# A change to a kernel

A Trainium2 kernel in raw Bass. Each change is traced through the code before it is run; then its result is given, and at the end why.

## The inputs

The reference program's inputs, by name, type and shape:

~~~text
x: float32 [4, 512, 256]
ctx_1024: float32 [4, 1024, 256]
L0_attn_Wq: float32 [256, 256]
L0_attn_bq: float32 [256]
L0_attn_Wk: float32 [256, 256]
L0_attn_bk: float32 [256]
L0_attn_Wv: float32 [256, 2048]
L0_attn_bv: float32 [2048]
L0_attn_gamma: float32 [256]
L0_attn_beta: float32 [256]
L0_xattn_Wq: float32 [256, 1024]
L0_xattn_Wk: float32 [256, 1024]
L0_xattn_Wv: float32 [256, 1024]
L0_xattn_Wo: float32 [1024, 256]
L0_ffn_router_w: float32 [8, 256]
L0_ffn_w1_w: float32 [8, 1024, 256]
L0_ffn_w1_b: float32 [8, 1024]
L0_ffn_w2_w: float32 [8, 256, 1024]
L0_ffn_w2_b: float32 [8, 256]
L0_ffn_wg_w: float32 [8, 1024, 256]
L0_ffn_wg_b: float32 [8, 1024]
L1_attn_W_qkv: float32 [256, 768]
L1_attn_qn_w: float32 [256]
L1_attn_kn_w: float32 [256]
L1_attn_W_out: float32 [256, 256]
L1_attn_b_out: float32 [256]
L1_xattn_Wv: float32 [16, 16]
L1_xattn_Wk: float32 [16, 16]
L1_xattn_Wq: float32 [16, 16]
L1_xattn_Wo: float32 [256, 256]
L1_xattn_bo: float32 [256]
L1_ffn_gate_w: float32 [16, 256]
L1_ffn_w_gate: float32 [16, 256, 128]
L1_ffn_w_up: float32 [16, 256, 128]
L1_ffn_w_down: float32 [16, 128, 256]
L1_ffn_sw_gate: float32 [256, 128]
L1_ffn_sw_up: float32 [256, 128]
L1_ffn_sw_down: float32 [128, 256]
~~~

## The kernel

This version passes the check below. Parts that the changes do not touch are left out, as marked.

~~~python
from contextlib import ExitStack
import numpy as np
import concourse.bass as bass
from concourse import mybir
F32 = mybir.dt.float32
F32R = mybir.dt.float32r
BF16 = mybir.dt.bfloat16
I32 = mybir.dt.int32
ALU = mybir.AluOpType
ACT = mybir.ActivationFunctionType
AX = mybir.AxisListType
P = 128
NT = 16
NB = 4
D = 256
S = 512
SX = 1024
# ... lines 18 to 20 left out
NBLK = (2 * NT * P + 8 * (BLK - 1)) // BLK
# ... lines 22 to 25 left out
    def wait_ge(self, sem, n):
        if n > self.met.get(sem.name, 0):
            self.met[sem.name] = n
            self.e.wait_ge(sem, n)
# ... lines 30 to 32 left out
    def add(self, *use):
        self.at[use] = len(self.order)
        self.order.append(use)
    def bank(self, *use):
        return self.banks[self.at[use] % len(self.banks)]
# ... lines 38 to 40 left out
def program(nc, a, out):
    with ExitStack() as ctx:
        def sem(name):
            return ctx.enter_context(nc.semaphore(name))
# ... lines 45 to 47 left out
        def stage_sems(c, k, tag, names, skip=0):
            first = kept + k % 2 * set_n + skip
            assert skip + len(names.split()) <= set_n
            return {n: c.enter_context(nc.semaphore(f"{tag}_{n}", first + i)) for i, n in enumerate(names.split())}
        def enter(e, k, clears=False):
# ... lines 53 to 55 left out
            if clears:
                first = kept + (k - 1) % 2 * set_n
                e.wait_ge(g["past"], 5 * k)
                e.e.sem_clear(range(first, first + set_n)).then_inc(g["clean"], 1)
        def sbuf(c, name, shape, dt=F32):
            return c.enter_context(nc.sbuf_tensor(name, shape, dt))
        xs = nc.dram_tensor("xs", (NBLK * BLK, D), F32, kind="Internal").ap()
        ys = nc.dram_tensor("ys", (NBLK * BLK, D), F32, kind="Internal").ap()
        yd = [nc.dram_tensor(f"yd{i}", (4, S), F32, kind="Internal").ap() for i in range(2)]
        yr = [nc.dram_tensor(f"yr{i}", (4, S), F32, kind="Internal").ap() for i in range(2)]
        PS = ctx.enter_context(nc.psum_tensor("PS", [P, 8, 512], F32))
        one_bank = [PS[:, i, :] for i in range(8)]
        x = sbuf(ctx, "x", [P, NT, D])
        xT = sbuf(ctx, "xT", [P, 2, NT * P])
        ident = sbuf(ctx, "ident", [P, P])
# ... lines 71 to 75 left out
        ln = sems("ln", "st ag eps rstd nrm tp xt")
        def wide(v, n):
            return v.unsqueeze(2).broadcast_to([P, v.shape[1], n])
        def dve_stats(dve, j, b):
            for i in range(4):
                dve.e.bn_stats(st6[:, i, :], x[:, 4 * b + i, :]).then_inc(ln["st"], 1)
            for i in range(4):
                dve.wait_ge(ln["st"], 4 * j + i + 1)
                dve.e.bn_aggr(mv[:, i, :], st6[:, i, :]).then_inc(ln["ag"], 1)
        def pool_rstd(pool, j):
            pool.wait_ge(ln["ag"], 4 * j + 4)
            pool.wait_ge(ln["nrm"], 4 * j)
            pool.e.tensor_scalar(rstd[:], mv[:, :, 1], LN_EPS, None, ALU.add).then_inc(ln["eps"], 1)
            pool.wait_ge(ln["eps"], j + 1)
            pool.wait_ge(g["ex"], 1)
            pool.e.tensor_tensor(rstd[:], rstd[:], ex[:, 0, 0:4], ALU.pow).then_inc(ln["rstd"], 1)
        def dve_norm(dve, j, b, dst=None):
            dve.wait_ge(ln["ag"], 4 * j + 4)
            dve.wait_ge(ln["rstd"], j + 1)
            for i in range(4):
                t = 4 * b + i
                dve.e.tensor_scalar(x[:, t, :] if dst is None else dst(t), x[:, t, :], mv[:, i, 0:1], rstd[:, i:i + 1],
                                    ALU.subtract, ALU.mult).then_inc(ln["nrm"], 1)
        def pe_turn(pe, j, b, h, bank, src=None):
            pe.wait_ge(ln["nrm"], 4 * j + 2 * h + 2)
            pe.wait_ge(g["ident"], 16)
            for tt in range(2):
                t = 4 * b + 2 * h + tt
                v = x[:, t, :] if src is None else src(t)
                for k in range(2):
                    m = pe.e.transpose(bank[:, (tt * 2 + k) * P:(tt * 2 + k + 1) * P], v[:, k * P:(k + 1) * P], ident[:])
            m.then_inc(ln["tp"], 1)
        def act_turn(act, j, b, h, bank, cols=None):
            v = bank.rearrange("p (t k n) -> p k t n", t=2, k=2)
            t0 = (4 * b + 2 * h) * P
            o = xT[:, :, t0:t0 + 2 * P].rearrange("p k (t n) -> p k t n", t=2)
            act.wait_ge(ln["tp"], 2 * j + h + 1)
            for k in range(2):
                if cols is None:
                    act.e.activation(o[:, k], v[:, k], ACT.Copy).then_inc(ln["xt"], 1)
# ... lines 116 to 122 stand in the diff
            wq = sbuf(c, "a_wq", [P, 2, D])
            wk = sbuf(c, "a_wk", [P, 2, D])
            wvs = sbuf(c, "a_wvs", [P, 2, D])
            bvs = sbuf(c, "a_bvs", [P, D])
            cols = sbuf(c, "a_cols", [P, 4, 2])
            xh = sbuf(c, "a_xh", [P, NT // 2, D])
            wv = sbuf(c, "a_wv", [P, 2, 8 * D])
            bvb = sbuf(c, "a_bvb", [P, 8 * D])
            zt = sbuf(c, "zt", [P, NBLK * BLK * D // P // 16])
            K = [[sbuf(c, f"a_K{i}{j}", [P, S], F32R) for j in range(2)] for i in range(NBK)]
            Q = [[sbuf(c, f"a_Q{i}{j}", [P, S], F32R) for j in range(2)] for i in range(NBK)]
# ... lines 134 to 143 stand in the diff
            onef = sbuf(c, "a_onef", [P, 32])
# ... lines 145 to 179 stand in the diff
                    elif name == "tp":
                        ring.add("tp", 4 + v // 2, i)
            def take(pe, *use):
# ... lines 183 to 191 stand in the diff
                    elif name == "v":
                        pe.wait_ge(s["vc"], v + 1)
                    elif name == "ot":
                        pe.wait_ge(s["res"], 16 * (v // 2) + 4 * i + 4)
                    elif name == "tp":
                        pe.wait_ge(ln["xt"], 4 * v + 2 * i + 2)
                return ring.bank(*use)
            def head(h):
                return slice(32 * h, 32 * h + 32)
            def scores(pe, u, t):
                if not 0 <= u < n:
                    return
                gt, Ku, Qu = u * T + t, K[u % NBK], Q[u % NBK]
                if t == 0:
# ... lines 206 to 211 stand in the diff
                pe.wait_ge(s["nm"], u + 1)
                for h in range(4):
                    m = pe.e.matmul(one_bank[h], oner[head(h), :], NM[u % 2][head(h), :], start=False, stop=True)
                m.then_inc(s["score"], 1)
# ... lines 216 to 226 left out
            def pe_prog(pe):
                for u, t in windows():
                    scores(pe, u, t)
                    for name, v, j in side(u, t):
                        b, hg = v // 2, v % 2
# ... lines 232 to 245 stand in the diff
                        elif name in ("k", "q"):
                            bank = take(pe, name, v, j)
                            pe.wait_ge(s["qk"], 48)
                            pe.wait_ge(ln["xt"], 4 * b + 4)
                            for kk in range(2):
                                m = pe.e.matmul(bank, (wk if name == "k" else wq)[:, kk, hg * P:(hg + 1) * P],
                                                xT[:, kk, b * S:(b + 1) * S], start=kk == 0, stop=kk == 1)
# ... lines 253 to 271 stand in the diff
                            pe_turn(pe, v, v, j, take(pe, "tp", v, j), lambda t: xh[:, t % 8, :])
            def act_prog(act):
                act.e.dma_start(cols[:], a["a_cols"]).then_inc(s["qk"], 16)
                act.e.dma_start(wk[:], a["a_wk"]).then_inc(s["qk"], 16)
                act.e.dma_start(wq[:], a["a_wq"]).then_inc(s["qk"], 16)
                act.e.dma_start(wv[:], a["a_wv"]).then_inc(s["wv"], 16)
                act.e.dma_start(bvb[:], a["a_bv"].partition_broadcast(P)).then_inc(s["bv"], 16)
                for u, t in windows():
# ... lines 280 to 286 left out
                    for name, v, j in side(u, t):
# ... lines 288 to 309 left out
                        elif name == "tp0":
                            act.wait_ge(s["qk"], 48)
                            act_turn(act, v, v, j, ring.bank("tp", v, j), cols)
            def dve_prog(dve):
                for u, t in windows():
# ... lines 315 to 330 stand in the diff
                                                ALU.add).then_inc(s["vc"], 1)
                        elif name == "rec":
# ... lines 333 to 346 stand in the diff
                        elif name == "nr":
                            dve_norm(dve, 4 + b, b)
                        elif name == "st0":
                            dve.wait_ge(g[f"x{v}"], 16)
                            dve_stats(dve, v, v)
# ... lines 352 to 362 stand in the diff
                for i in range(2):
                    pool.e.memset(Mq[i][:], 0.0).then_inc(s["pad"], 1)
                pool.e.memset(oner[:].bitcast(F32), 1.0).then_inc(s["one"], 1)
                pool.e.memset(onef[:], 1.0).then_inc(s["one"], 1)
                for u, t in windows():
                    for name, v, j in side(u, t):
                        if name in ("k", "q"):
                            p = 2 * v + (0 if name == "k" else 1)
                            hi, lo = (K if name == "k" else Q)[v % NBK]
# ... lines 372 to 374 left out
                            pool.e.tensor_tensor(lo[:], F[p % 3][:], hi[:].bitcast(F32), ALU.subtract).then_inc(s["lo"], 1)
                        elif name == "mul":
                            pool.wait_ge(s[f"rb{v % 2}"], 16 * 4 * (v // 2 + 1))
                            pool.wait_ge(s["ev"], 2 * (v + 1))
                            pool.wait_ge(s["ob"], 4 * (v // 2 - 1))
                            pool.e.tensor_tensor(OT[v // 2 % 2][:, v % 2, :], E[v % 2][0][:], R[v % 2][:], ALU.mult).then_inc(s["mul"], 1)
                        elif name == "st":
# ... lines 382 to 387 stand in the diff
                            xsz = xs.rearrange("(p r) d -> p (r d)", p=P)
                            zn = zt.shape[1]
                            for q in range(16):
                                pool.e.dma_start(xsz[:, q * zn:(q + 1) * zn], zt[:]).then_inc(g["xz"], 16)
            def sp_prog(sp):
                for b in range(NB):
                    sp.e.dma_start(x[:, 4 * b:4 * b + 4, :],
                                   a["x"].rearrange("(t p) d -> p t d", p=P)[:, 4 * b:4 * b + 4, :]).then_inc(g[f"x{b}"], 16)
                    if b == 0:
# ... lines 397 to 403 stand in the diff
                            sp.wait_ge(s[f"den{v % 2}"], 16 * (v // 2 + 1))
                            sp.wait_ge(s[f"dr{v % 2}"], 16 * (v // 2))
                            sp.e.dma_start(C[v % 2][:], yd[v % 2].rearrange("h (a n) -> (h a) n", n=16)).then_inc(s[f"dc{v % 2}"], 16)
                        elif name == "rec":
                            sp.wait_ge(s["rec"], v + 1)
                            sp.wait_ge(s[f"rb{v % 2}"], 16 * 4 * (v // 2))
                            sp.e.dma_start(yr[v % 2].rearrange("h (a n) -> (h a) n", n=16), C[v % 2][:]).then_inc(s[f"dr{v % 2}"], 16)
                            sp.wait_ge(s[f"dr{v % 2}"], 16 * (v // 2 + 1))
                            sp.wait_ge(s["mul"], v - 1)
                            for h in range(4):
                                sp.e.dma_start(R[v % 2][32 * h:32 * h + 32, :], yr[v % 2][h].partition_broadcast(32)).then_inc(s[f"rb{v % 2}"], 16)
                        elif name == "prefetch":
# ... lines 416 to 424 stand in the diff
            K = [[sbuf(c, f"x_K{i}{j}", [P, SX], F32R) for j in range(2)] for i in range(NBK)]
            Q = [[sbuf(c, f"x_Q{i}{j}", [P, S], F32R) for j in range(2)] for i in range(NBK)]
            V = [sbuf(c, f"x_V{i}", [P, 8, P]) for i in range(3)]
            Pt = [sbuf(c, f"x_P{i}", [P, 2, S]) for i in range(6)]
            A = [sbuf(c, f"x_A{i}", [P, 2, S]) for i in range(2)]
            E = [sbuf(c, f"x_E{i}", [P, S]) for i in range(2)]
            R = [sbuf(c, f"x_R{i}", [P, S]) for i in range(2)]
            OT = [sbuf(c, f"x_OT{i}", [P, 2, S]) for i in range(2)]
            Mx = [sbuf(c, f"x_Mx{i}", [P, 2, 4, 2]) for i in range(2)]
            Mq = [sbuf(c, f"x_Mq{i}", [P, 4, P]) for i in range(2)]
# ... lines 435 to 439 left out
            kb = [sbuf(c, f"x_kb{i}", [P, 8]) for i in range(2)]
            mb = [sbuf(c, f"x_mb{i}", [P, SX], BF16) for i in range(2)]
            junk = [sbuf(c, f"x_junk{i}", [P, 512], BF16) for i in range(2)]
            ring = Turns(one_bank[5:8])
            ob = one_bank[4]
            at = {
                0: [("max", 1, 4), ("max", 1, 5), ("k", 2, 0), ("pv", 0, 0), ("max", 1, 6), ("max", 1, 7), ("ev", -1, 0), ("ind", 2, 0),
                    ("wo", -2, 1), ("res", -2, 1)],
                1: [("max", 1, 8), ("max", 1, 9), ("k", 2, 1), ("mb", 2, 0), ("den", -1, 0), ("pv", 0, 1), ("max", 1, 10), ("max", 1, 11),
                    ("rec", -1, 0), ("rec", -1, 1), ("st", -2, 0)],
                2: [("max", 1, 12), ("max", 1, 13), ("q", 2, 0), ("mb", 2, 1), ("rec", -1, 2), ("pv", 0, 2), ("max", 1, 14), ("max", 1, 15),
                    ("v", 2, 0), ("rec", -1, 3), ("mul", -1, 0), ("nr", -2, 0)],
# ... lines 452 to 461 stand in the diff
                    pair = name in ("wo", "res") and v % 2 == 0
                    last = name in ("st", "nr", "tp") and v % 8 != 7
                    ends = name == "pv" and not 0 <= u * T + t - 1 < n * T
                    if name == "pv" and not ends:
                        o.append((name, u, t))
                    elif name != "pv" and 0 <= v < n and not (first or pair or last):
                        o.append((name, v, i))
# ... lines 469 to 476 stand in the diff
                prev = ring.before(*use)
                if prev is not None:
                    name, v, i = prev
                    if name == "max":
                        pe.wait_ge(s["red"], 16 * v + i + 1)
                    elif name == "turn":
                        pe.wait_ge(s["nm"], v + 1)
                    elif name in ("k", "q"):
                        pe.wait_ge(s["lo"], 3 * v + (i + 1 if name == "k" else 3))
                    elif name == "v":
                        pe.wait_ge(s["vc"], 2 * v + i + 1)
                    elif name == "wo":
# ... lines 489 to 494 stand in the diff
                        pe.wait_ge(xw["kb"], v // 8 + 1)
                    elif name == "tp":
                        pe.wait_ge(ln["xt"], 4 * v + 2 * i + 2)
                return ring.bank(*use)
            def max_of(j):
                return j // 4, j // 2 % 2, j % 2
            def head(h):
# ... lines 502 to 508 stand in the diff
                Ku, Qu = K[u % NBK], Q[u % NBK]
                if t == 0:
                    pe.wait_ge(s["lo"], 3 * (u + 1))
                    pe.wait_ge(s["one"], 2)
# ... lines 513 to 534 left out
            def pe_prog(pe):
                begin(pe)
                for u, t in windows():
                    scores(pe, u, t)
                    for name, v, j in side(u, t):
# ... lines 540 to 542 left out
                        elif name == "max":
                            qt, half, h = max_of(j)
# ... lines 545 to 577 left out
                        elif name == "wo":
# ... lines 579 to 581 left out
                            for i in range(2):
                                qt = 2 * j + i
# ... lines 584 to 594 left out
                        elif name == "kb":
                            bank = take(pe, "kb", v, j)
                            for kt in range(8):
                                for kk in range(2):
                                    m = pe.e.matmul(bank[:, kt:kt + 1], ind[:, kk, kt * P:(kt + 1) * P], oneb[:, 0:1],
                                                    start=kk == 0, stop=kk == 1)
# ... lines 601 to 606 stand in the diff
                for u, t in windows():
                    for i in range(2):
                        gt, kt = 2 * (u * T + t) + i, 2 * t + i
                        if 0 <= u < n:
                            act.wait_ge(xw["kb"], u // 8 + 1)
# ... lines 612 to 616 left out
                    for name, v, j in side(u, t):
# ... lines 618 to 632 left out
                        elif name == "ev":
                            act.wait_ge(s["pv"], 8 * (v + 1))
                            act.wait_ge(s["mul"], v - 1)
                            act.e.activation(E[v % 2][:], ob, ACT.Copy).then_inc(s["ev"], 1)
                        elif name == "den":
                            act.wait_ge(s["den"], v + 1)
                            act.wait_ge(s["mul"], v - 1)
# ... lines 640 to 645 stand in the diff
                begin(dve)
                for u, t in windows():
                    for name, v, j in side(u, t):
                        b = v // 8
                        if name == "max":
                            qt, half, h = max_of(j)
# ... lines 652 to 662 left out
                        elif name in ("k", "q"):
                            p = 3 * v + (j if name == "k" else 2)
                            r = slice(j * 512, j * 512 + 512)
                            hi, lo = (o[:, r] for o in (K if name == "k" else Q)[v % NBK])
                            dve.wait_ge(s["hi"], p + 1)
                            dve.wait_ge(s["score"], 8 * (v - NBK + 1))
                            dve.e.tensor_tensor(lo, ring.bank(name, v, j), hi.bitcast(F32), ALU.subtract).then_inc(s["lo"], 1)
# ... lines 670 to 673 left out
                        elif name == "res":
                            xv = x[:, 4 * b + 2 * j:4 * b + 2 * j + 2, :]
                            dve.wait_ge(s["ob"], 2 * (v // 2) + j + 1)
                            dve.wait_ge(s["res"], 2 * (v // 2) + j - 1)
                            dve.e.tensor_tensor(xv, ring.bank("wo", v, j).rearrange("p (t d) -> p t d", t=2), xv, ALU.add).then_inc(s["res"], 1)
# ... lines 679 to 685 left out
                            dve.e.tensor_scalar(mb[b % 2][:, j * 512:(j + 1) * 512], ring.bank("mb", v, j), 0.5, NEG,
                                                ALU.is_lt, ALU.mult).then_inc(xw["mb"], 1)
                        elif name == "kb":
                            dve.wait_ge(xw["cm"], 3 * b + 3)
                            dve.wait_ge(s["exp"], 64 * (b - 1))
                            dve.e.tensor_scalar(kb[b % 2][:], ring.bank("kb", v, j)[:, 0:8], 0.5, NEG, ALU.is_lt, ALU.mult).then_inc(xw["kb"], 1)
                        elif name == "st":
                            dve.wait_ge(s["res"], 8 * (b + 1))
# ... lines 694 to 699 stand in the diff
                for i in range(2):
                    pool.e.memset(Mq[i][:], 0.0).then_inc(s["pad"], 1)
                pool.e.memset(oner[:].bitcast(F32), 1.0).then_inc(s["one"], 1)
                pool.e.memset(onef[:], 1.0).then_inc(s["one"], 1)
                for u, t in windows():
# ... lines 705 to 712 left out
                    for name, v, j in side(u, t):
                        if name == "mul":
                            pool.wait_ge(s["ev"], v + 1)
                            pool.wait_ge(s["rec"], 4 * (v + 1))
                            pool.wait_ge(s["ob"], 2 * (v // 2 - 1))
# ... lines 718 to 729 stand in the diff
                                sp.e.dma_start(cT[(b + 1) % 2][:], a["ctxT"][b + 1]).then_inc(xw[f"c{(b + 1) % 2}"], 16)
                            if v + 2 < n:
                                sp.wait_ge(s["vm"], 2 * (v + 1))
                                sp.wait_ge(s["proj"], 3 * (v + 1))
                                sp.e.dma_start(w[v % 2][:], a["x_w"][(v + 2) % 8]).then_inc(xw[f"w{v % 2}"], 16)
            return pe_prog, act_prog, dve_prog, pool_prog, sp_prog
        def l1_cross(c, wy, nx):
            wo, bo, wqk, wv, kone = wy["wo"], wy["bo"], wy["wqk"], wy["wv"], wy["kone"]
            cT = [wy["c0"], wy["c1"]]
            n, T, NBK, scale = 16, 8, 3, 1.0 / 16
            s = stage_sems(c, 4, "y", "proj hi cf lo vm vc one max red mq turn nm score exp pv ev rec mul ob res xb "
                                      "row0 row1 den0 den1 dc0 dc1 dr0 dr1 rb0 rb1 gsq gpow gs gtp gT xsq xpow rt lg sig chain")
            K = [[sbuf(c, f"y_K{i}{j}", [P, SX], F32R) for j in range(2)] for i in range(NBK)]
            Q = [[sbuf(c, f"y_Q{i}{j}", [P, S], F32R) for j in range(2)] for i in range(NBK)]
# ... lines 744 to 746 left out
            E = [sbuf(c, "y_E0", [P, S]), nx["E"]]
            C = [sbuf(c, "y_C0", [P, 16]), nx["C"]]
            R = [sbuf(c, "y_R0", [P, S]), nx["R"]]
            OT = [sbuf(c, "y_OT0", [P, 4, S]), nx["OT"]]
            gw, gn = nx["gw"], nx["gn"]
            Mx = [sbuf(c, f"y_Mx{i}", [P, 4, 4, 2]) for i in range(2)]
            Mq = [sbuf(c, f"y_Mq{i}", [P, 4, 4]) for i in range(2)]
# ... lines 754 to 756 left out
            ob = one_bank[4]
# ... lines 758 to 777 left out
            def side(u, t):
                o = []
                for name, du, i in at[t]:
# ... lines 781 to 784 left out
                    once = name == "v" and v % 2 or name == "pv"
                    last = name in ("wo", "res", "st", "nr", "tp") and v % 4 != 3
                    first = name == "xb" and v % 4
                    later = v == n - 1 and name in ("rec", "mul", "wo", "res", "st", "nr", "tp")
# ... lines 789 to 797 left out
            def take(pe, *use):
                prev = ring.before(*use)
                if prev is not None:
                    name, v, i = prev
                    if name == "max":
                        pe.wait_ge(s["red"], 32 * v + i + 1)
                    elif name == "turn":
                        pe.wait_ge(s["nm"], v + 1)
                    elif name in ("k", "q"):
                        pe.wait_ge(s["cf"], 3 * v + (i + 1 if name == "k" else 3))
                    elif name == "v":
                        pe.wait_ge(s["vc"], 2 * (v // 2) + i + 1)
                    elif name == "wo":
                        pe.wait_ge(s["res"], 4 * (v // 4) + i + 1)
                    elif name == "tp":
                        pe.wait_ge(ln["xt"], 4 * v + 2 * i + 2)
                    elif name == "gwt":
                        pe.wait_ge(s["gT"], 1)
                return ring.bank(*use)
# ... lines 817 to 979 left out
                            dve.e.tensor_tensor(xv, ring.bank("wo", v, j)[:, 0:D], xv, ALU.add).then_inc(s["res"], 1)
# ... lines 981 to 1012 left out
                            pool.e.tensor_tensor(w[1][:, r], F[p % 3][:], w[0][:, r].bitcast(F32), ALU.subtract).then_inc(s["lo"], 1)
# ... lines 1014 to 1017 left out
                            pool.e.tensor_tensor(OT[v // 4 % 2][:, v % 4, :], E[v % 2][:], R[v % 2][:], ALU.mult).then_inc(s["mul"], 1)
# ... lines 1019 to 1325 left out
                    v.tensor_copy(XBT[j % 2][:], A[a_block(j) % 2].rearrange("p (k n) -> p k n", k=2)).then_inc(m["xt"], 1)
# ... lines 1327 to 1449 left out
            def take(pe, ring, *use):
                prev = ring.before(*use)
                if prev is not None:
                    name, n, i = prev
                    if name == "tp":
                        pe.wait_ge(ln["xt"], 4 * n + 2 * i + 2)
                    elif name == "kv":
                        pe.wait_ge(l["kb"], 4 * n + 2 * i + 2)
                    elif name == "qt":
                        pe.wait_ge(l["qtc"], 2 * n + i + 1)
                    elif name == "f1":
                        pe.wait_ge(l["at"], 2 * n + 2)
                    elif name == "f2":
                        pe.wait_ge(l["aT"], n + 1)
                    elif name == "f3":
                        pe.wait_ge(l["res"], n + 1)
                return ring.bank(*use)
# ... lines 1467 to 1589 left out
                            dve.e.tensor_tensor(kvb[:, b, hf, 0:P], bank[:, 0:P], bd[:, 0:P], ALU.mult).then_inc(l["kb"], 1)
                            dve.e.tensor_scalar(kvb[:, b, hf, P:P + 8], bd[:, P:P + 8], bank[:, P:P + 1], None, ALU.mult).then_inc(l["kb"], 1)
# ... lines 1592 to 1771 left out
                            v.tensor_tensor(xv, A[i].rearrange("p (t d) -> p t d", t=2), xv, ALU.add).then_inc(s["res"], 1)
# ... lines 1773 to 1794 left out
                pool.e.tensor_tensor(OT[:, 3, :], E[:], R[:], ALU.mult).then_inc(s["mul"], 1)
# ... lines 1796 to 1823 left out
        yw = sems("yp", "w c0 c1 bo xb")
        lw = sems("lp", "w b")
        mx = sems("mp", "sc ga0 ga1 ga2 ga3 ga4 ga5 ga6 ga7")
        nw = sems("np", "gw wg0 wg1 wg2 wd0 wd1 wd2")
        nx = {}
        stages = []
# ... lines 1830 to 1839 stand in the diff
            with ExitStack() as c2:
                wl = {n: sbuf(c2, f"l_{n}", sh) for n, sh in (("w", [P, 2, 768]), ("wo", [P, 2, D]), ("qkw", [P, 512]),
                                                             ("bo", [P, D]), ("bd", [P, P + 8]))}
                m = stage_sems(c2, 2, "m", "rw cst rt lg pe chain M gate scan pm own pos posi gtp gT b2m b2x xtp xt up g h down y "
                                           "xb0 xb1 xb2 fb0 fb1 fb2 w0 w1 w2 v0 v1 v2 ys0 ys1")
# ... lines 1845 to 1913 left out
    wv = np.zeros((8, 16, 8, 16), np.float32)
# ... lines 1915 to 1921 left out
    wo = np.zeros((16, 32, D), np.float32)
# ... lines 1923 to 1942 left out
~~~

## The check

Each version is built for the chip and then run in the instruction-level simulator with its race detector on. The run must end, and the outputs must be finite and agree with the reference within bounds. A version can fail by a data race, a semaphore race, a deadlock, NaN or inf, wrong values, a read of memory that it has not written, or a refusal by the build. The simulator fills memory that was never written with NaN and refuses most reads of bytes that still belong to an earlier tile. The race detector takes semaphore waits and drains, with what follows from them, as order. Queue order serves between TensorE's matmuls and transposes, except in the row-tile case below; on another engine it does not order a compute instruction's write after an earlier compute instruction's read, whatever the distance. It also counts as data races, when nothing orders them, two engines on one PSUM bank and 32-partition quadrant, reads included; two matmuls from different row tiles of one tiling mode into one bank and quadrant; and two Pool instructions in which different Q7 cores both read or both write the same 16 partitions, the cores being counted from each operand's start partition. A wait on an engine's compute instruction covers its earlier compute instructions. Most reads of SBUF or PSUM bytes last written under another tensor's name are refused, padding included.

## Change 1, to the kernel above

~~~diff
--- before.py
+++ after.py
@@ -116,7 +116,19 @@
                 else:
                     act.e.activation(o[:, k], v[:, k], ACT.Identity, bias=cols[:, 1, k:k + 1],
                                      scale=cols[:, 0, k:k + 1]).then_inc(ln["xt"], 1)
-        def l0_attention(c, w_x, cT_x):
+        def pe_spread(pe, OT, j, bank):
+            half, g2 = j % 2, j // 2
+            for cc in range(4):
+                m = pe.e.transpose(bank[0:64, cc * P:(cc + 1) * P], OT[:, g2, 4 * half + cc::8], ident[:])
+            return m
+        def dve_spread(dve, done, bank, j, b):
+            half, g2 = j % 2, j // 2
+            vw = bank[0:64, :].rearrange("p (c g j) -> p c g j", c=4, g=4)
+            for gi in range(4):
+                h = g2 * 4 + gi
+                xv = x[(h % 2) * 64:(h % 2) * 64 + 64, 4 * b + h // 2, half * P:(half + 1) * P].rearrange("p (c j) -> p c j", j=32)
+                dve.e.tensor_tensor(xv, vw[:, :, gi, :], xv, ALU.add).then_inc(done, 1)
+        def l0_attention(c, w_x, cT_x, ax):
             n, T, NBK, scale = 8, 4, 3, 32 ** -0.5
             s = stage_sems(c, 0, "a", "proj hi cf lo vm vc max red turn nm score exp pv ev rec mul ob res one pad sum qk wv bv zt "
                                       "den0 den1 dc0 dc1 dr0 dr1 rb0 rb1")
@@ -134,10 +146,10 @@
             F = [sbuf(c, f"a_F{i}", [P, S]) for i in range(3)]
             V = [sbuf(c, f"a_V{i}", [P, 4, P]) for i in range(3)]
             Pt = [sbuf(c, f"a_P{i}", [P, 2, S]) for i in range(6)]
-            E = [[sbuf(c, f"a_E{i}{j}", [P, S]) for j in range(2)] for i in range(2)]
-            C = [sbuf(c, f"a_C{i}", [P, 16]) for i in range(2)]
-            R = [sbuf(c, f"a_R{i}", [P, S]) for i in range(2)]
-            OT = [sbuf(c, f"a_OT{i}", [P, 2, S]) for i in range(2)]
+            E = [[sbuf(c, f"a_E0{j}", [P, S]) for j in range(2)], [ax["E0"], ax["E1"]]]
+            C = [sbuf(c, "a_C0", [P, 16]), ax["C"]]
+            R = [sbuf(c, "a_R0", [P, S]), ax["R"]]
+            OT = [sbuf(c, "a_OT0", [P, 2, S]), ax["OT"]]
             Mq = [sbuf(c, f"a_Mq{i}", [P, 4, P]) for i in range(2)]
             NM = [sbuf(c, f"a_NM{i}", [P, S], F32R) for i in range(2)]
             oner = sbuf(c, "a_oner", [P, P], F32R)
@@ -145,35 +157,35 @@
             ring = Turns(one_bank[6:8])
             ob = one_bank[4:6]
             at = {
-                0: [("tp", -3, 0), ("max", 1, 4), ("max", 1, 5), ("k", 2, 0), ("pv", 0, 0), ("ev", -1, 0), ("max", 1, 6), ("max", 1, 7),
-                    ("ot", -2, 0), ("ot", -2, 1)],
-                1: [("tp", -3, 1), ("max", 1, 8), ("max", 1, 9), ("q", 2, 0), ("pv", 0, 1), ("max", 1, 10), ("max", 1, 11),
-                    ("ot", -2, 2), ("ot", -2, 3)],
-                2: [("max", 1, 12), ("max", 1, 13), ("pv", 0, 2), ("v", 2, 0), ("rec", -1, 0), ("st", -2, 0), ("max", 1, 14), ("max", 1, 15)],
-                3: [("max", 2, 0), ("max", 2, 1), ("pv", 0, 3), ("turn", 1, 0), ("max", 2, 2), ("max", 2, 3), ("nr", -2, 0),
-                    ("mul", -1, 0)],
+                0: [("tp", -3, 0), ("k", 2, 0), ("max", 1, 2), ("pv", 0, 0), ("ev", -1, 0), ("max", 1, 3), ("ot", -2, 0), ("ot", -2, 1)],
+                1: [("tp", -3, 1), ("q", 2, 0), ("max", 1, 4), ("pv", 0, 1), ("max", 1, 5), ("ot", -2, 2), ("ot", -2, 3)],
+                2: [("v", 2, 0), ("max", 1, 6), ("pv", 0, 2), ("max", 1, 7), ("rec", -1, 0), ("st", -2, 0)],
+                3: [("turn", 1, 0), ("max", 2, 0), ("pv", 0, 3), ("max", 2, 1), ("mul", -1, 0), ("nr", -2, 0)],
             }
-            once = {(-2, 0): [("st0", 0, 0), ("nr0", 0, 0), ("tp0", 0, 0), ("tp0", 0, 1)], (-2, 2): [("sums", 0, 0)],
-                    (-1, 0): [("st0", 1, 0), ("nr0", 1, 0)], (-1, 1): [("tp0", 1, 0), ("tp0", 1, 1)],
-                    (0, 2): [("st0", 2, 0), ("nr0", 2, 0)], (0, 3): [("tp0", 2, 0), ("tp0", 2, 1), ("zeros", 0, 0)],
-                    (1, 0): [("prefetch", 0, 0)],
-                    (1, 2): [("st0", 3, 0), ("nr0", 3, 0)], (1, 3): [("tp0", 3, 0), ("tp0", 3, 1)]}
+            once = {(0, 0): [("v", 0, 0), ("tp0", 1, 0), ("tp0", 1, 1)], (0, 1): [("v", 1, 0)], (0, 3): [("zeros", 0, 0), ("prefetch", 0, 0)],
+                    (1, 1): [("st0", 2, 0), ("nr0", 2, 0)], (1, 2): [("tp0", 2, 0), ("tp0", 2, 1)],
+                    (2, 2): [("st0", 3, 0), ("nr0", 3, 0)], (2, 3): [("tp0", 3, 0), ("tp0", 3, 1)]}
+            first = ([("st0", 0, 0), ("nr0", 0, 0), ("tp0", 0, 0), ("tp0", 0, 1), ("k", 0, 0), ("q", 0, 0), ("sums", 0, 0)]
+                     + [("max", 0, j) for j in range(4)] + [("k", 1, 0)] + [("max", 0, j) for j in range(4, 8)]
+                     + [("turn", 0, 0), ("q", 1, 0), ("max", 1, 0), ("max", 1, 1), ("st0", 1, 0), ("nr0", 1, 0)])
             def windows():
-                return [(u, t) for u in range(-2, n + 3) for t in range(T)]
+                return [(-1, 0)] + [(u, t) for u in range(n) for t in range(T)] + [(n, 0), (n, 1)]
             def side(u, t):
+                if u < 0:
+                    return first
                 o = list(once.get((u, t), ()))
                 for name, du, i in at[t]:
                     v = u + du
                     second = name in ("ot", "st", "nr", "tp") and v % 2 == 0
-                    ends = not 0 <= u * T + t - 1 < n * T
-                    if name == "pv" and not ends:
+                    later = v == n - 1 and name in ("rec", "mul", "ot", "st", "nr", "tp")
+                    if name == "pv" and 0 < u * T + t <= n * T:
                         o.append((name, u, t))
-                    elif name != "pv" and 0 <= v < n and not second:
+                    elif name != "pv" and 0 <= v < n and not (second or later):
                         o.append((name, v, i))
                 return o
             for u, t in windows():
                 for name, v, i in side(u, t):
-                    if name in ("max", "turn", "k", "q", "v", "ot"):
+                    if name in ("turn", "k", "q", "v", "ot"):
                         ring.add(name, v, i)
                     elif name == "tp0":
                         ring.add("tp", v, i)
@@ -183,9 +195,7 @@
                 prev = ring.before(*use)
                 if prev is not None:
                     name, v, i = prev
-                    if name == "max":
-                        pe.wait_ge(s["red"], 16 * v + i + 1)
-                    elif name == "turn":
+                    if name == "turn":
                         pe.wait_ge(s["nm"], v + 1)
                     elif name in ("k", "q"):
                         pe.wait_ge(s["cf"], 2 * v + (1 if name == "k" else 2))
@@ -206,6 +216,7 @@
                     pe.wait_ge(s["lo"], 2 * (u + 1))
                     pe.wait_ge(s["one"], 2)
                 pe.wait_ge(s["exp"], 2 * gt)
+                pe.wait_ge(s["red"], min(8 * (u + 1) + 2 * t + 2, 8 * n))
                 for i, (k, q) in enumerate(((0, 0), (0, 1), (1, 0))):
                     for h in range(4):
                         pe.e.matmul(one_bank[h], Ku[k][head(h), t * P:(t + 1) * P], Qu[q][head(h), :], start=i == 0, stop=False)
@@ -232,14 +243,17 @@
                         if name == "pv":
                             values(pe, v * T + j - 1)
                         elif name == "max":
-                            qt, h = j // 4, j % 4
-                            bank = take(pe, "max", v, j)
+                            qt, pp = j // 2, j % 2
                             pe.wait_ge(s["hi"], 2 * (v + 1))
-                            pe.e.matmul(bank, Q[v % NBK][0][head(h), qt * P:(qt + 1) * P], K[v % NBK][0][head(h), :],
-                                        start=True, stop=True).then_inc(s["max"], 1)
+                            pe.wait_ge(s["red"], 8 * v + j - 1)
+                            pe.wait_ge(s["exp"], 2 * (u * T + t) + pp + 1)
+                            for h in (2 * pp, 2 * pp + 1):
+                                m = pe.e.matmul(one_bank[h], Q[v % NBK][0][head(h), qt * P:(qt + 1) * P], K[v % NBK][0][head(h), :],
+                                                start=True, stop=True)
+                            m.then_inc(s["max"], 1)
                         elif name == "turn":
                             bank = take(pe, "turn", v, j)
-                            pe.wait_ge(s["red"], 16 * (v + 1))
+                            pe.wait_ge(s["red"], 8 * (v + 1))
                             for qt in range(4):
                                 m = pe.e.transpose(bank[:, qt * P:(qt + 1) * P], Mq[v % 2][:, qt, :], ident[:])
                             m.then_inc(s["turn"], 1)
@@ -253,19 +267,16 @@
                             m.then_inc(s["proj"], 1)
                         elif name == "v":
                             bank = take(pe, "v", v, j)
-                            pe.wait_ge(s["sum"], 2)
+                            pe.wait_ge(s["sum"], 14)
                             for kt in range(4):
                                 for kk in range(2):
                                     m = pe.e.matmul(bank[:, kt * P:(kt + 1) * P], xT[:, kk, b * S + kt * P:b * S + (kt + 1) * P],
                                                     wvs[:, kk, hg * P:(hg + 1) * P], start=kk == 0, stop=kk == 1)
                             m.then_inc(s["vm"], 1)
                         elif name == "ot":
-                            half, g2 = j % 2, j // 2
                             bank = take(pe, "ot", v, j)
                             pe.wait_ge(s["mul"], v + 1)
-                            for cc in range(4):
-                                m = pe.e.transpose(bank[0:64, cc * P:(cc + 1) * P], OT[b % 2][:, g2, 4 * half + cc::8], ident[:])
-                            m.then_inc(s["ob"], 1)
+                            pe_spread(pe, OT[b % 2], j, bank).then_inc(s["ob"], 1)
                         elif name == "tp":
                             pe_turn(pe, 4 + b, b, j, take(pe, "tp", 4 + b, j))
                         elif name == "tp0":
@@ -315,16 +326,16 @@
                     for name, v, j in side(u, t):
                         b, hg = v // 2, v % 2
                         if name == "max":
-                            qt, h = j // 4, j % 4
+                            qt, pp = j // 2, j % 2
                             if j == 0:
                                 dve.wait_ge(s["pad"], 2)
                                 dve.wait_ge(s["turn"], v - 1)
-                            dve.wait_ge(s["max"], 16 * v + j + 1)
-                            dve.e.tensor_reduce(Mq[v % 2][:, qt, 32 * h:32 * h + 1], ring.bank("max", v, j), AX.X,
+                            dve.wait_ge(s["max"], 8 * v + j + 1)
+                            dve.e.tensor_reduce(Mq[v % 2][:, qt, 64 * pp:64 * pp + 64:32], PS[:, 2 * pp:2 * pp + 2, :], AX.X,
                                                 ALU.max).then_inc(s["red"], 1)
                         elif name == "v":
                             dve.wait_ge(s["vm"], v + 1)
-                            dve.wait_ge(s["sum"], 2)
+                            dve.wait_ge(s["sum"], 14)
                             dve.wait_ge(s["pv"], T * (v - 2))
                             dve.e.tensor_tensor(V[v % 3][:], ring.bank("v", v, 0).rearrange("p (t n) -> p t n", t=4),
                                                 bvs[:, hg * P:(hg + 1) * P].unsqueeze(1).broadcast_to([P, 4, P]),
@@ -333,14 +344,8 @@
                             dve.wait_ge(s[f"dc{v % 2}"], 16 * (v // 2 + 1))
                             dve.e.reciprocal(C[v % 2][:], C[v % 2][:]).then_inc(s["rec"], 1)
                         elif name == "ot":
-                            half, g2 = j % 2, j // 2
                             dve.wait_ge(s["ob"], 4 * b + j + 1)
-                            vw = ring.bank("ot", v, j)[0:64, :].rearrange("p (c g j) -> p c g j", c=4, g=4)
-                            for gi in range(4):
-                                h = g2 * 4 + gi
-                                xv = x[(h % 2) * 64:(h % 2) * 64 + 64, 4 * b + h // 2, half * P:(half + 1) * P].rearrange(
-                                    "p (c j) -> p c j", j=32)
-                                dve.e.tensor_tensor(xv, vw[:, :, gi, :], xv, ALU.add).then_inc(s["res"], 1)
+                            dve_spread(dve, s["res"], ring.bank("ot", v, j), j, b)
                         elif name == "st":
                             dve.wait_ge(s["res"], 16 * (b + 1))
                             dve_stats(dve, 4 + b, b)
@@ -352,11 +357,6 @@
                         elif name == "nr0":
                             dve.wait_ge(ln["tp"], 2 * (v - 1))
                             dve_norm(dve, v, v, lambda t: xh[:, t % 8, :])
-                        elif name == "sums":
-                            dve.wait_ge(s["wv"], 16)
-                            dve.e.tensor_reduce(wvs[:], wv[:].rearrange("p k (c i) -> p k c i", i=8), AX.X, ALU.add).then_inc(s["sum"], 1)
-                            dve.wait_ge(s["bv"], 16)
-                            dve.e.tensor_reduce(bvs[:], bvb[:].rearrange("p (c i) -> p c i", i=8), AX.X, ALU.add).then_inc(s["sum"], 1)
             def pool_prog(pool):
                 pool.e.memset(ex[:, 0, :], -0.5).then_inc(g["ex"], 1)
                 pool.e.memset(ex[:, 1, :], 0.5).then_inc(g["half"], 1)
@@ -382,6 +382,14 @@
                             pool_rstd(pool, 4 + v // 2)
                         elif name == "st0":
                             pool_rstd(pool, v)
+                        elif name == "sums":
+                            pool.wait_ge(s["wv"], 16)
+                            pool.wait_ge(s["bv"], 16)
+                            wvi, bvi = (w[:].rearrange(f"p {d}(c i) -> p {d}c i", i=8) for w, d in ((wv, "k "), (bvb, "")))
+                            for i in range(1, 8):
+                                pool.wait_ge(s["sum"], 2 * (i - 1))
+                                pool.e.tensor_tensor(wvs[:], wvi[:, :, :, 0] if i == 1 else wvs[:], wvi[:, :, :, i], ALU.add).then_inc(s["sum"], 1)
+                                pool.e.tensor_tensor(bvs[:], bvi[:, :, 0] if i == 1 else bvs[:], bvi[:, :, i], ALU.add).then_inc(s["sum"], 1)
                         elif name == "zeros":
                             pool.e.memset(zt[:], 0.0).then_inc(s["zt"], 1)
                             pool.wait_ge(s["zt"], 1)
@@ -397,7 +405,7 @@
                         sp.e.dma_start(ident[:], a["ident"]).then_inc(g["ident"], 16)
                 for u, t in windows():
                     for name, v, j in side(u, t):
-                        if name == "ev":
+                        if name == "ev" and v < n - 1:
                             sp.wait_ge(s["ev"], 2 * v + 1)
                             sp.wait_ge(s[f"dc{v % 2}"], 16 * (v // 2))
                             sp.e.dma_start(yd[v % 2], E[v % 2][1][0:P:32, :]).then_inc(s[f"den{v % 2}"], 16)
@@ -416,9 +424,9 @@
                             sp.e.dma_start(w_x[:], a["x_w"][0]).then_inc(xw["w0"], 16)
                             sp.e.dma_start(cT_x[:], a["ctxT"][0]).then_inc(xw["c0"], 16)
             return pe_prog, act_prog, dve_prog, pool_prog, sp_prog
-        def l0_cross(c, cT0, w0):
+        def l0_cross(c, cT0, w0, ax):
             n, T, NBK, scale = 32, 4, 3, 0.125
-            s = stage_sems(c, 1, "x", "proj hi lo vm vc max red mq turn nm score exp pv add ev den dc rec mul ob res one pad")
+            s = stage_sems(c, 1, "x", "proj hi lo vm vc max red mq turn nm score exp pv add ev den dc rec mul ob res one pad aden adc arec adr arb amul aob ares")
             wo = sbuf(c, "x_wo", [P, 8, D])
             cT = [cT0, sbuf(c, "x_cT1", [P, 2, SX])]
             w = [w0, sbuf(c, "x_w1", [P, 2, 3, P])]
@@ -452,10 +460,13 @@
                 3: [("kb", 2, 0), ("mq", 1, 0), ("v", 2, 1), ("max", 2, 0), ("max", 2, 1), ("pv", 0, 3), ("turn", 1, 0), ("max", 2, 2),
                     ("max", 2, 3), ("wo", -1, 0), ("res", -1, 0), ("tp", -2, 0), ("tp", -2, 1)],
             }
+            before = {(-2, 3): [("arec", 7, 0)], (-1, 2): [("amul", 7, 0)], (0, 0): [("aot", 7, 0)], (0, 1): [("aot", 7, 1)],
+                      (0, 2): [("aot", 7, 2)], (0, 3): [("aot", 7, 3)], (1, 0): [("ast", 3, 0)], (1, 1): [("anr", 3, 0)],
+                      (1, 2): [("atp", 3, 0)], (1, 3): [("atp", 3, 1)]}
             def windows():
                 return [(u, t) for u in range(-2, n + 3) for t in range(T)]
             def side(u, t):
-                o = []
+                o = list(before.get((u, t), ()))
                 for name, du, i in at[t]:
                     v = u + du
                     first = name in ("ind", "mb", "kb") and v % 8
@@ -469,8 +480,10 @@
                 return o
             for u, t in windows():
                 for name, v, i in side(u, t):
-                    if name in ("max", "turn", "k", "q", "v", "wo", "den", "mb", "kb"):
+                    if name in ("max", "turn", "k", "q", "v", "wo", "den", "mb", "kb", "aot"):
                         ring.add(name, v, i)
+                    elif name == "atp":
+                        ring.add("tp", 7, i)
                     elif name == "tp":
                         ring.add("tp", 8 + v // 8, i)
             def take(pe, *use):
@@ -489,6 +502,8 @@
                         pe.wait_ge(s["res"], 2 * (v // 2) + i + 1)
                     elif name == "den":
                         pe.wait_ge(s["dc"], v + 1)
+                    elif name == "aot":
+                        pe.wait_ge(s["ares"], 4 * i + 4)
                     elif name == "mb":
                         pe.wait_ge(xw["mb"], 2 * (v // 8) + i + 1)
                     elif name == "kb":
@@ -502,7 +517,7 @@
                 return slice(64 * h, 64 * h + 64)
             def begin(e, clears=False):
                 enter(e, 1, clears)
-                e.wait_ge(ln["xt"], 4 * 8)
+                e.wait_ge(ln["xt"], 4 * 7)
             def scores(pe, u, t):
                 if not 0 <= u < n:
                     return
@@ -601,6 +616,12 @@
                             m.then_inc(xw["cm"], 1)
                         elif name == "tp":
                             pe_turn(pe, 8 + b, b, j, take(pe, "tp", 8 + b, j))
+                        elif name == "aot":
+                            bank = take(pe, "aot", v, j)
+                            pe.wait_ge(s["amul"], 1)
+                            pe_spread(pe, ax["OT"], j, bank).then_inc(s["aob"], 1)
+                        elif name == "atp":
+                            pe_turn(pe, 7, 3, j, take(pe, "tp", 7, j))
             def act_prog(act):
                 begin(act)
                 act.e.dma_start(wo[:], a["x_wo"]).then_inc(xw["wo"], 16)
@@ -640,6 +661,8 @@
                             act.e.activation(R[v % 2][:], ring.bank("den", v, 0), ACT.Copy).then_inc(s["dc"], 1)
                         elif name == "tp":
                             act_turn(act, 8 + v // 8, v // 8, j, ring.bank("tp", 8 + v // 8, j))
+                        elif name == "atp":
+                            act_turn(act, 7, 3, j, ring.bank("tp", 7, j))
             def adds(gt):
                 return 7 * (gt // 8) + max(gt % 8 - 1, 0)
             def dve_prog(dve):
@@ -694,6 +717,17 @@
                             dve_stats(dve, 8 + b, b)
                         elif name == "nr":
                             dve_norm(dve, 8 + b, b)
+                        elif name == "arec":
+                            dve.wait_ge(s["adc"], 16)
+                            dve.e.reciprocal(ax["C"][:], ax["C"][:]).then_inc(s["arec"], 1)
+                        elif name == "aot":
+                            dve.wait_ge(s["aob"], j + 1)
+                            dve_spread(dve, s["ares"], ring.bank("aot", v, j), j, 3)
+                        elif name == "ast":
+                            dve.wait_ge(s["ares"], 16)
+                            dve_stats(dve, 7, 3)
+                        elif name == "anr":
+                            dve_norm(dve, 7, 3)
             def pool_prog(pool):
                 begin(pool)
                 pool.e.memset(oneb[:], 1.0).then_inc(xw["ones"], 1)
@@ -718,12 +752,26 @@
                             pool.e.tensor_tensor(OT[v // 2 % 2][:, v % 2, :], E[v % 2][:], R[v % 2][:], ALU.mult).then_inc(s["mul"], 1)
                         elif name == "st":
                             pool_rstd(pool, 8 + v // 8)
+                        elif name == "amul":
+                            pool.wait_ge(s["arb"], 16 * 4)
+                            pool.e.tensor_tensor(ax["OT"][:, 1, :], ax["E0"][:], ax["R"][:], ALU.mult).then_inc(s["amul"], 1)
+                        elif name == "ast":
+                            pool_rstd(pool, 7)
             def sp_prog(sp):
                 begin(sp, True)
+                sp.e.dma_start(yd[1], ax["E1"][0:P:32, :]).then_inc(s["aden"], 16)
                 sp.e.dma_start(w[1][:], a["x_w"][1]).then_inc(xw["w1"], 16)
+                sp.wait_ge(s["aden"], 16)
+                sp.e.dma_start(ax["C"][:], yd[1].rearrange("h (a n) -> (h a) n", n=16)).then_inc(s["adc"], 16)
                 for u, t in windows():
                     for name, v, j in side(u, t):
-                        if name == "v" and j == 1:
+                        if name == "arec":
+                            sp.wait_ge(s["arec"], 1)
+                            sp.e.dma_start(yr[1].rearrange("h (a n) -> (h a) n", n=16), ax["C"][:]).then_inc(s["adr"], 16)
+                            sp.wait_ge(s["adr"], 16)
+                            for h in range(4):
+                                sp.e.dma_start(ax["R"][32 * h:32 * h + 32, :], yr[1][h].partition_broadcast(32)).then_inc(s["arb"], 16)
+                        elif name == "v" and j == 1:
                             b = v // 8
                             if v % 8 == 0 and b + 1 < NB:
                                 sp.wait_ge(s["vm"], 16 * b)
@@ -1830,10 +1878,11 @@
         with ExitStack() as c1:
             cT_x = sbuf(c1, "x_cT0", [P, 2, SX])
             w_x = sbuf(c1, "x_w", [P, 2, 3, P])
+            ax = {n: sbuf(c1, f"ax_{n}", sh) for n, sh in (("E0", [P, S]), ("E1", [P, S]), ("C", [P, 16]), ("R", [P, S]), ("OT", [P, 2, S]))}
             with ExitStack() as c0:
-                stages.append(l0_attention(c0, w_x, cT_x))
+                stages.append(l0_attention(c0, w_x, cT_x, ax))
             with ExitStack() as c0:
-                stages.append(l0_cross(c0, cT_x, w_x))
+                stages.append(l0_cross(c0, cT_x, w_x, ax))
         with ExitStack() as c1:
             wy = {n: sbuf(c1, f"y_{n}", sh) for n, sh in (("wo", [P, 4, D]), ("bo", [P, D]), ("wqk", [P, 2, 2, P]), ("wv", [P, P]), ("kone", [P, 1]),
                                                          ("c0", [P, SX]), ("c1", [P, SX]))}
~~~

### Trace

1. Hunks in order.
 - `pe_spread`/`dve_spread`: the `ot` bodies become helpers, and `l0_attention` gains `ax`.
 - `E[1]`, `C[1]`, `R[1]`, `OT[1]` become `ax` tensors.
 - Tables, `once`, `first`, `windows`, `side`: the run-in is one window (-1,0). The run-out is (8,0), (8,1). The tail of v=7 is dropped. `max` leaves the ring.
 - `take` and `scores`: the max branch goes and a `red` wait comes in.
 - PE/DVE `max`: 8 pairs per v, in banks 0-3.
 - `sums` moves from DVE to Pool, and `sum` counts to 14.
 - SP skips `ev` of v=7.
 - `l0_cross`: eight semaphores, `before`, ring uses `aot` and `tp` 7, `begin` at xt 28, and new branches on PE, ACT, DVE, Pool and SP.
 - `ax` is allocated in `c1`.

2. Helpers. Bank rows 0:64, the `::8` slices, the four adds and `done` match the removed text. `pe_spread` returns the last transpose, so `ob` still rises once per j and `res` four times.

3. Can score and max collide in banks 0-3? Max j uses pair pp=j%2 and waits `red >= 8*v+j-1`, so max j-2, the same pair's last max, has been reduced. For v=1, j=0 that is 7, which is max(0,6). It also waits `exp >= 2*(u*T+t)+pp+1`, the exp of half pp in this window. The exp lines (280 to 286) are left out. Two increments per window and `Pt` of shape [P,2,S] fit one pair each.
 Scores wait `red >= min(8*(u+1)+2*t+2, 64)`. `first` issues 8+2=10, and scores(0,0) needs 10. Window (0,0) adds max(1,2) and (1,3), and (0,1) needs 12. (0,3) adds max(2,0) and (2,1), giving 18, and (1,0) needs 18. (5,3) reaches 58 and (6,0) needs 58. (6,2) reaches 64, and (6,3) with all of u=7 need 64. No count is asked before it is issued.

4. Row tiles: head h contracts on partitions 32h and writes bank h, for max, scores and the `oner` matmul alike. One bank never sees two of these row tiles. The Trainium skill's PSUM page names different row tiles in one bank as the collision between TensorE writes, and that does not arise.

5. DVE reduce: input `PS[:, 2*pp:2*pp+2, :]` is [P,2,512], and output columns 64pp and 64pp+32 are [P,2]. These are heads 2pp and 2pp+1. VectorE may read PSUM, and the output is fp32 in SBUF. `turn` waits red 8(v+1), and (0,2) completes v=1 before turn(1) at (0,3).

6. Does the run-in order block? Ring uses are tp00, tp01, k0, q0, k1, turn0, q1, v0, tp10, tp11, k2. v0 follows turn0 (nm 1). tp10 follows q1 (cf 4). tp11 follows v0 (vc 1). k2 follows tp10 (xt 6) and then needs xt 8. DVE does nr0(1) at the end of `first` and v0 at the start of (0,0), so each release comes earlier in its engine's list. max(1,2) needs exp 1, which needs scores(0,0), already issued. V(0) and V(1) are made at (0,0) and (0,1); values(0) runs at (0,1), values(4) at (1,1). k4 at (2,0) needs xt 12, and block 2 turns at (1,2). k6 at (4,0) needs 16, and block 3 turns at (2,3).

7. Statistics reuse: does DVE overwrite `mv` under an unordered earlier read? Before st0(1), DVE waits on maxes whose PE work follows nrm of j=0. Before st0(2) at (1,1), it waits on vm of v=2, after PE's tp0 of block 1. Before st0(3), maxes at (1,3) and later follow tp0 of block 2. The `xh` reuse waits tp 2 and 4, both issued earlier. The order holds.

8. Pool `sums`: `wvi` is [P,2,256,8] and `wvs` [P,2,256]; `bvi` is [P,256,8] and `bvs` [P,256]. At i=2 the wait is 2, at i=7 it is 12, so both earlier sums have landed before reuse; the total is 14. Both loads are waited at 16. All operands are SBUF starting at partition 0, so each core keeps its partitions. That wait matters because the skill's GPSIMD page says consecutive Pool instructions are no barrier. Readers wait 14.

9. Run-out: pv of gt 31 and ev(7) are in (8,0). tp of block 2 is in (8,0) and (8,1), giving xt 28. ot(5) is at (7,0) and (7,1), st at (7,2), nr at (7,3). So `begin` at 28 can be met. ACT wrote both parts of E(7) before the increment to 28, so SP and Pool may read `ax["E0"]` and `ax["E1"]`, still under the same names.

10. Does mul(6), at (7,3) on Pool, remain uncovered by xt 28? rstd 6 precedes it, so yes. It reads `a_E00` and `a_R0`, which later tensors may overlay. By the printed sizes these lie near cross `E` and `R`, written after scores. Scores wait `one` 2, from Pool memsets that follow mul(6), so the reads are covered. Its write to `ax["OT"][:, 0]` is covered for PE by `amul`, a later Pool instruction.

11. The clear: SP clears set 0 after `past` 5, and increments of mul(6) and ev(7) no longer have waiters. Whether `past` covers them lies in lines 53 to 55, left out. `l1_cross` already uses `later` in the same way with the same `enter`, which weakens the suspicion but does not prove it closed.

12. Deferred chain. SP copies E1 to yd[1] (aden), waits, then loads C (adc). DVE reciprocates at (-2,3). SP writes yr[1], waits adr, then sends four broadcasts (arb 64). Pool multiplies at (-1,2). PE `aot` runs at (0,0) to (0,3). Earlier users of yd[1], yr[1], C, R (v=5) precede xt 28 through mul(5), ob and res. On SP, `arec` stands before ("v",0,1) in window (-2,3), so no wait blocks it.

13. `aot` is first in its window for PE and DVE, after scores(0,0), whose nm and lo were produced earlier. Its ring release is ares 4j+4. `ast` waits ares 16; j=7 gives ag 32, nrm 32, xt 32, before j=8 at (9,1). xT block 3 is first needed by q of v=24. Does PE wait for xt 32? The third later ring use after ("tp",7,1) waits 4*7+2+2=32, long before that.

14. Names: x now has 31 in its set, while y holds over 40 under the same assertion. Attention space is unchanged; cross grows by about 10 KiB and its total cannot be formed, since several allocations are left out.

15. The riskiest new access is max in the score banks. The `red` minimum in `scores` and the `exp` wait at pp+1 close it. Residual doubts are the unseen `enter` and the space total. No printed line shows a fault, so a pass is forecast.

Verdict before the run: it passes the check (chance of passing: 80 in 100).

### Result

The version passed the check. It also gave the right result on a Trainium2 chip.

## Why change 1 passed

A near version deadlocked:

~~~text
DeadlockException: Deadlock detected!
simulate(): machine quiescent with 12 timeline(s) still parked — deadlock:
  Core 0: ACT waits for an instruction of its own.
  Core 0: ACT is stuck at I-14318 (DMACopy, kernel.py:627): ln_xt (Sem116) is 26 and must be >= 28. ACT I-14402 (Activation, kernel.py:115) would add 1, but comes 45 instructions after this wait, on the same engine; 67 more instructions would add to it.
  Core 0: PL is stuck at I-24006 (Memset, kernel.py:733): ln_xt (Sem116) is 26 and must be >= 28. ACT I-14402 (Activation, kernel.py:115) would add 1, but comes 45 instructions after I-14318, where ACT is stuck; 67 more instructions would add to it.
[cut]
~~~

From that version to this one:

~~~diff
--- before.py
+++ after.py
@@ -170,5 +170,5 @@
                      + [("turn", 0, 0), ("q", 1, 0), ("max", 1, 0), ("max", 1, 1), ("st0", 1, 0), ("nr0", 1, 0)])
             def windows():
-                return [(-1, 0)] + [(u, t) for u in range(n) for t in range(T)] + [(n, 0)]
+                return [(-1, 0)] + [(u, t) for u in range(n) for t in range(T)] + [(n, 0), (n, 1)]
             def side(u, t):
                 if u < 0:
@@ -179,5 +179,5 @@
                     second = name in ("ot", "st", "nr", "tp") and v % 2 == 0
                     later = v == n - 1 and name in ("rec", "mul", "ot", "st", "nr", "tp")
-                    if name == "pv" and u * T + t > 0:
+                    if name == "pv" and 0 < u * T + t <= n * T:
                         o.append((name, u, t))
                     elif name != "pv" and 0 <= v < n and not (second or later):
~~~

The easiest place to break is the shortened run-out. `l0_cross` starts behind `e.wait_ge(ln["xt"], 4 * 7)`, so attention itself must make 28 increments. Each `act_turn` makes two. The `tp0` turns of four blocks give 16 and the `tp` turns of blocks 0, 1 and 2 give 12. Those stand in `at` as `("tp", -3, 0)` at t=0 and `("tp", -3, 1)` at t=1, so block 2 (v=5) gets its halves in windows (8,0) and (8,1).

The near version's `windows()` ended with `[(n, 0)]`. The half of (8,1) was never issued and `ln_xt` stopped at 26. The message shows this: ACT at the `DMACopy` I-14318 needs 28, while the next increment, I-14402, comes 45 instructions later on ACT itself. Pool is stuck at its `Memset` on the same count.

`[(n, 0), (n, 1)]` supplies the last two increments. The pv test must narrow with it: `0 < u * T + t <= n * T` admits (8,0), index 32, for tile 31, and rejects (8,1), index 33, which would ask for a tile 32 that does not exist (not run).

The rule comes from the code and the message: a wait cannot be met by increments behind it on the waiting engine.

The trace in hindsight. Step 9 decided it: it placed block 2's turns "in (8,0) and (8,1), giving xt 28", the exact count that the near version missed. Step 15 named the score banks as the riskiest access instead; the run does not test that ranking. Recounted, no count is false. The reason that step 8 gives for the wait between the sums does not fit, though: the page's warning is about a Pool instruction that reads what a different Q7 core wrote, and step 8 itself keeps each core on its own partitions. Step 10 guessed the overlay of `a_E00` and `a_R0`. Steps 3, 11 and 14 leaned on left-out exp, `enter` and allocation lines. The pass settles these doubts for this build and the simulator: the space suffices, and the clear and the late reads raised no report. The given chip run came out right as well.

To carry over. When a run-out is shortened and the next stage's start count lowered, add up by hand the increments still issued before that wait, window by window, and check that each added window brings in no index past the end.
